# A change to a kernel

A Trainium2 kernel in Tile. Each change is traced through the code before it is run; then its result is given, and at the end why.

## The inputs

From the reference program:

~~~python
kernel_name = 'mk_hybrid_d1_jaxref_r8_02cb15'
~~~

The reference program's inputs, by name, type and shape:

~~~text
L0_attn_a_x: float32 [2, 1024, 256]
L0_attn_a_w_qkv: float32 [256, 288]
L0_attn_a_b_qkv: float32 [288]
L0_attn_a_w_fc: float32 [256, 256]
L0_attn_a_b_fc: float32 [256]
L0_attn_b_Wq: float32 [256, 256]
L0_attn_b_Wk: float32 [256, 256]
L0_attn_b_Wv: float32 [256, 256]
L0_attn_b_Wo: float32 [256, 256]
L0_ffn_w12: float32 [8, 256, 256]
L0_ffn_w3: float32 [8, 256, 128]
L0_ffn_router_w: float32 [8, 256]
L0_ffn_expert_bias: float32 [8]
L0_ffn_sw1: float32 [1024, 256]
L0_ffn_sw2: float32 [1024, 256]
L0_ffn_sw3: float32 [256, 1024]
~~~

## The kernel

This version passes the check below.

~~~python
from collections import deque
from contextlib import ExitStack
from functools import partial
import numpy as np
import concourse.bass as bass
import concourse.tile as tile
from concourse import mybir
from concourse.masks import make_identity
from concourse._compat import with_exitstack
F32 = mybir.dt.float32
I32 = mybir.dt.int32
AF = mybir.ActivationFunctionType
ALU = mybir.AluOpType
AX = mybir.AxisListType
P = 128
BATCH, SEQ, E = 2, 1024, 256
H, D = 16, 16
NG = 4
TB = 512
NTB = BATCH * SEQ // TB
NX, HS, HR = 8, 1024, 128
NS = HS // 128
NT = 2 * SEQ // 128 + NX - 1
EC = E // P
NEG = -1e30
R_SHIFT, R_LO, R_HI = 16, 17, 18
ENGINES = {
    mybir.EngineType.PE,
    mybir.EngineType.DVE,
    mybir.EngineType.Activation,
    mybir.EngineType.Pool,
    mybir.EngineType.SP,
}
SLOPES = [0.5 ** (h * 8.0 / H) for h in range(1, H + 1)]
@with_exitstack
def tile_block(ctx: ExitStack, tc: tile.TileContext, a: dict, out: bass.AP):
    nc = tc.nc
    const = ctx.enter_context(tc.tile_pool(name="const", bufs=1))
    lnp = ctx.enter_context(tc.tile_pool(name="ln", bufs=3))
    ap = ctx.enter_context(tc.tile_pool(name="attn", bufs=2))
    dp = ctx.enter_context(tc.tile_pool(name="attn_dr", bufs=2, space=bass.MemoryType.DRAM))
    fp = ctx.enter_context(tc.tile_pool(name="ffn", bufs=2))
    pool = ctx.enter_context(tc.tile_pool(name="psum", bufs=1, space=bass.MemoryType.PSUM))
    xs = []
    for tb in range(NTB):
        t = const.tile([P, TB // P, E], F32, tag=f"x{tb}", name=f"x{tb}")
        nc.sync.dma_start(t, a["x"][tb * TB : (tb + 1) * TB, :].rearrange("(t p) d -> p t d", p=P))
        xs.append(t)
    def load(name, shape, src, eng):
        t = const.tile(shape, F32, tag=name, name=name)
        eng.dma_start(t, src)
        return t
    def rows(ap):
        return ap.rearrange("(c p) n -> p c n", p=P)
    def attention_weights(s, eng):
        w = {}
        for n in ("wk", "wv"):
            src = a[f"{s}_{n}"]
            w[n] = load(f"{s}_{n}", [P, src.shape[0] // P, src.shape[1]], rows(src), eng)
        w["bias"] = load(f"{s}_bias", list(a[f"{s}_bias"].shape), a[f"{s}_bias"], eng)
        return w
    def load_over(w, n, eng):
        src = a[f"{'ab'[w]}_{n}"]
        t = const.tile([P, src.shape[0] // P, src.shape[1]], F32, tag=n, name=f"{'ab'[w]}_{n}")
        eng.dma_start(t, rows(src))
        ws[w][n] = t
    ws = [attention_weights("a", nc.scalar), None]
    load_over(0, "wq", nc.scalar)
    load_over(0, "wo", nc.scalar)
    bv = load("a_bv", [P, D], a["a_bv"].partition_broadcast(P), nc.scalar)
    bo = load("a_bo", [P, E], a["a_bo"].partition_broadcast(P), nc.scalar)
    nc.vector.tensor_scalar(ws[0]["bias"][:, 0:NG], ws[0]["bias"][:, 0:NG], D**-0.5, None, ALU.mult)
    w_r = load("router", [P, EC, NX], rows(a["router"]), nc.gpsimd)
    e_bias = load("ebias", [P, NX], a["ebias"].partition_broadcast(P), nc.gpsimd)
    w_3 = load("w3", [P, NS, E], a["w3"], nc.gpsimd)
    ws[1] = attention_weights("b", nc.gpsimd)
    ident = const.tile([P, P], F32, tag="ident", name="ident")
    make_identity(nc, ident)
    hidden_keys = const.tile([P, TB], F32, tag="hidden", name="hidden")
    nc.gpsimd.memset(hidden_keys, 0.0)
    nc.gpsimd.affine_select(
        out=hidden_keys[:, TB - P : TB],
        in_=hidden_keys[:, TB - P : TB],
        compare_op=ALU.is_ge,
        fill=NEG,
        base=0,
        pattern=[[-1, P]],
        channel_multiplier=1,
    )
    later_keys = const.tile([P, P], F32, tag="later", name="later")
    nc.gpsimd.memset(later_keys, 0.0)
    nc.gpsimd.affine_select(
        out=later_keys,
        in_=later_keys,
        compare_op=ALU.is_ge,
        fill=NEG,
        base=0,
        pattern=[[1, P]],
        channel_multiplier=-1,
    )
    lower = const.tile([P, NX, NX], F32, tag="lower", name="lower")
    nc.gpsimd.memset(lower, 1.0)
    nc.gpsimd.affine_select(
        out=lower, in_=lower, compare_op=ALU.is_gt, fill=0.0, base=0, pattern=[[1, NX], [-1, NX]], channel_multiplier=0
    )
    before = const.tile([P, P], F32, tag="before", name="before")
    nc.gpsimd.memset(before, 1.0)
    nc.gpsimd.affine_select(
        out=before, in_=before, compare_op=ALU.is_gt, fill=0.0, base=0, pattern=[[1, P]], channel_multiplier=-1
    )
    ones = const.tile([P, P], F32, tag="ones", name="ones")
    nc.gpsimd.memset(ones, 1.0)
    tile_at = const.tile([P, NT], F32, tag="tile_at", name="tile_at")
    nc.gpsimd.iota(tile_at, pattern=[[1, NT]], base=0, channel_multiplier=0, allow_small_or_imprecise_dtypes=True)
    row_at = const.tile([P, 1], F32, tag="row_at", name="row_at")
    nc.gpsimd.iota(row_at, pattern=[[0, 1]], base=0, channel_multiplier=1, allow_small_or_imprecise_dtypes=True)
    sorted_x = [dp.tile([NT * P, E], F32, tag=f"sx{i}", name=f"sx{i}", bufs=1) for i in range(2)]
    sorted_y = [dp.tile([NT * P, E], F32, tag=f"sy{i}", name=f"sy{i}", bufs=1) for i in range(2)]
    zeros = hidden_keys[:, 0:E]
    for t in sorted_x:
        nc.gpsimd.dma_start(t.rearrange("(j p) d -> p j d", p=P), zeros.unsqueeze(1).broadcast_to([P, NT, E]))
    nc.gpsimd.tensor_scalar(w_3, w_3, 0.5, None, ALU.mult)
    ps = [pool.tile([P, 2, 512], F32, tag=f"ps{i}", name=f"ps{i}") for i in range(4)]
    pairs, halves = deque(range(4)), []
    def one():
        if not halves:
            n, _ = two()
            halves.extend([(n, 0), (n, 1)])
        n, j = halves.pop(0)
        return (n, j), ps[n][:, j, :]
    def free_one(at):
        halves.insert(0, at)
        n = at[0]
        if (n, 0) in halves and (n, 1) in halves:
            halves.remove((n, 0))
            halves.remove((n, 1))
            pairs.append(n)
    turns_of = [0] * 4
    def two():
        n = pairs.popleft()
        turns_of[n] += 1
        return n, ps[n]
    def alone(at, ins):
        n, j = at
        own = ins.ins.engine
        key = f"bank{n}_{turns_of[n]}_"
        tc.add_to_no_dep_group(f"{key}{j}_{own}", ins.ins)
        for e in (mybir.EngineType.PE, mybir.EngineType.DVE, mybir.EngineType.Activation):
            if e != own:
                tc.declare_no_dep(ins.ins, group=f"{key}{1 - j}_{e}", reason="another bank of the pair")
    vector = deque()
    queue = deque()
    fill = deque()
    moves = deque()
    later = []
    def after(steps, f):
        later.append([steps, f])
    def chain(*steps):
        def run(i):
            steps[i][1]()
            if i + 1 < len(steps):
                steps[i + 1][0].append(partial(run, i + 1))
        steps[0][0].append(partial(run, 0))
    def layernorm_pieces(s, tb, xh):
        x = xs[tb]
        nt = TB // P
        st = lnp.tile([P, nt, 6], F32, tag="st", name=f"st{s}_{tb}")
        mv = lnp.tile([P, nt, 2], F32, tag="mv", name=f"mv{s}_{tb}")
        rstd = lnp.tile([P, nt], F32, tag="rstd", name=f"rstd{s}_{tb}")
        def stats(t):
            nc.vector.bn_stats(st[:, t, :], x[:, t, :])
            nc.vector.bn_aggr(mv[:, t, :], st[:, t, :])
        ve = lnp.tile([P, nt], F32, tag="ve", name=f"ve{s}_{tb}")
        tmp = lnp.tile([P, nt], F32, tag="tmp", name=f"tmp{s}_{tb}")
        def guess():
            nc.vector.tensor_scalar(ve, mv[:, :, 1], 1e-5, None, ALU.add)
            nc.vector.tensor_scalar(rstd.bitcast(I32), ve.bitcast(I32), 1, None, ALU.arith_shift_right)
            nc.vector.tensor_scalar(
                rstd.bitcast(I32), rstd.bitcast(I32), -1.0, float(0x5F3759DF), ALU.mult, ALU.add
            )
        def newton():
            nc.vector.scalar_tensor_tensor(tmp, ve, -0.5, rstd, ALU.mult, ALU.mult)
            nc.vector.tensor_tensor(tmp, tmp, rstd, ALU.mult)
            nc.vector.scalar_tensor_tensor(rstd, tmp, 1.5, rstd, ALU.add, ALU.mult)
        def apply(t):
            h = lnp.tile([P, E], F32, tag=f"xh{s % 2}", name=f"xh{s}_{tb}_{t}", bufs=8 if s % 2 else 4)
            nc.vector.tensor_scalar(
                h, x[:, t, :], mv[:, t, 0:1], rstd[:, t : t + 1], ALU.subtract, ALU.mult
            )
            xh.append(h)
        return [partial(stats, t) for t in range(nt)] + [guess, newton, newton, newton] + [partial(apply, t) for t in range(nt)]
    xts, xhs, turning = {}, {}, []
    def turn(s, tb, c, xh):
        if c == 0:
            xts[s, tb] = lnp.tile([P, EC, TB], F32, tag=f"xt{s % 2}", name=f"xt{s}_{tb}", bufs=1 + s % 2)
        xt = xts[s, tb]
        n, pt = one()
        for t in range(TB // P):
            alone(n, nc.tensor.transpose(pt[:, t * P : (t + 1) * P], xh[t][:, c * P : (c + 1) * P], ident))
        if c == 0:
            alone(n, nc.vector.tensor_copy(xt[:, c, :], pt))
        else:
            alone(n, nc.scalar.copy(xt[:, c, :], pt))
        free_one(n)
    def normalize(s, tb, then):
        xh = xhs[s, tb] = []
        def turns():
            todo = [partial(turn, s, tb, c, xh) for c in range(EC)] + [then]
            if s % 2:
                queue.extend(todo)
            else:
                turning.append(((s // 2, tb, 0), todo))
        vector.extend(layernorm_pieces(s, tb, xh) + [turns])
    LAG = 10
    units = [(w, tb, g4) for w in range(2) for tb in range(NTB) for g4 in range(NG)]
    qs, ks, vs, maxima = {}, {}, {}, {}
    def multi_query(w):
        return w == 0
    def key_tile(w, tb, g4):
        return ks[w, tb, 0 if multi_query(w) else g4]
    def queries(w, tb, g4):
        n, pq = one()
        for c in range(EC):
            alone(n, nc.tensor.matmul(
                pq,
                ws[w]["wq"][:, c, g4 * P : (g4 + 1) * P],
                xts[2 * w, tb][:, c, :],
                start=(c == 0),
                stop=(c == EC - 1),
            ))
        at = g4 if multi_query(w) else g4 * 2 + tb % 2
        q = ap.tile([P, TB], F32, tag="q", name=f"q{w}{tb}{g4}", bufs=5)
        qs[w, tb, g4] = q
        alone(n, nc.scalar.activation(q, pq, AF.Identity, bias=ws[w]["bias"][:, at : at + 1], scale=D**-0.5))
        free_one(n)
    def keys(w, tb, g4):
        n, pk = one()
        for c in range(EC):
            alone(n, nc.tensor.matmul(
                pk,
                ws[w]["wk"][:, c, g4 * P : (g4 + 1) * P],
                xts[2 * w, tb][:, c, :],
                start=(c == 0),
                stop=(c == EC - 1),
            ))
        k = ap.tile([P, TB], F32, tag="k", name=f"k{w}{tb}{g4}", bufs=9)
        ks[w, tb, g4] = k
        nb = ws[w]["bias"].shape[1]
        alone(n, nc.scalar.activation(k, pk, AF.Identity, bias=ws[w]["bias"][:, nb - 1 : nb]))
        free_one(n)
        if not multi_query(w):
            cols = slice(tb % 2 * TB, (tb % 2 + 1) * TB)
            for j, r in enumerate((R_LO, R_HI)):
                nc.gpsimd.dma_start(k[r:P:32, :], a["ramp"][j, cols].partition_broadcast(4))
    def values(w, tb, k0, vb, nh):
        nk = TB // P
        if k0 == 0:
            v = ap.tile([P, nk, nh, D + 1], F32, tag=f"v{w}", name=f"v{w}{tb}", bufs=3)
            nc.gpsimd.memset(v[:, :, :, D : D + 1], 1.0)
            vs[w, tb] = v
        v = vs[w, tb]
        n, pv = one()
        pv = pv[:, 0 : vb * nh * D].rearrange("p (k h d) -> p k h d", k=vb, d=D)
        for i in range(vb):
            kt = k0 + i
            for c in range(EC):
                alone(n, nc.tensor.matmul(
                    pv[:, i, :, :],
                    xts[2 * w, tb][:, c, kt * P : (kt + 1) * P],
                    ws[w]["wv"][:, c, :],
                    start=(c == 0),
                    stop=(c == EC - 1),
                ))
        if multi_query(w):
            alone(n, nc.vector.tensor_tensor(
                v[:, :, 0, 0:D], pv[:, :, 0, :], bv.unsqueeze(1).broadcast_to([P, nk, D]), ALU.add
            ))
        else:
            alone(n, nc.vector.tensor_copy(v[:, k0 : k0 + vb, :, 0:D], pv))
        free_one(n)
    def pieces(w, tb, g4):
        r = [partial(queries, w, tb, g4)]
        if not multi_query(w) or g4 == 0:
            r.append(partial(keys, w, tb, g4))
        if g4 == 0:
            nh = 1 if multi_query(w) else H
            vb = min(TB // P, TB // (nh * D))
            r += [partial(values, w, tb, k0, vb, nh) for k0 in range(0, TB // P, vb)]
        return r
    def heads(pr, lhs, l0, rhs, c0, c1):
        ns, pair = two()
        for j in range(2):
            r = slice((2 * pr + j) * 32, (2 * pr + j + 1) * 32)
            nc.tensor.matmul(pair[:, j, c0:c1], lhs[r, l0 : l0 + P], rhs[r, c0:c1], start=True, stop=True)
        return ns, pair
    def max_scores(n, t, ck, pr):
        w, tb, g4 = units[n]
        if t == ck == pr == 0:
            maxima[n] = (
                ap.tile([P, NG, TB // P], F32, tag="nm", name=f"nm{n}", bufs=3),
                ap.tile([P, NG, TB // P], F32, tag="mx", name=f"mx{n}", bufs=3),
            )
        wd = (t + 1) * P if ck == tb % 2 else TB
        return heads(pr, qs[w, tb, g4], t * P, key_tile(w, tb - tb % 2 + ck, g4), 0, wd)
    def max_read(n, t, ck, pr, ns, pair):
        w, tb, g4 = units[n]
        nm, mx = maxima[n]
        if ck == tb % 2:
            wd = (t + 1) * P
            for j in range(2):
                h = 2 * pr + j
                junk = ap.tile([P, TB], F32, tag="junk", name=f"junk{n}_{t}_{h}", bufs=1)
                nc.vector.tensor_tensor_reduce(
                    junk[:, 0:wd],
                    pair[:, j, 0:wd],
                    hidden_keys[:, TB - wd : TB],
                    -1.0,
                    -NEG,
                    ALU.add,
                    ALU.min,
                    nm[:, h, t : t + 1],
                )
        else:
            nc.vector.tensor_reduce(mx[:, 2 * pr : 2 * pr + 2, t], pair, AX.X, ALU.max, negate=True)
        pairs.append(ns)
    def max_end(n):
        w, tb, g4 = units[n]
        nm, mx = maxima.pop(n)
        if tb % 2 == 1:
            nc.vector.tensor_tensor(nm, nm, mx, ALU.min)
        bank, pm = one()
        pm = pm[0 : NG * 4, 0:P]
        alone(bank, nc.tensor.transpose(pm, nm.rearrange("p h t -> p (h t)"), ident))
        row = ap.tile([NG * 4, P], F32, tag="row", name=f"row{n}", bufs=2)
        alone(bank, nc.scalar.copy(row, pm))
        free_one(bank)
        nc.sync.dma_start(qs[w, tb, g4][R_SHIFT:P:32, :].rearrange("p (t i) -> p t i", i=P), row)
    def first_query(n, kb):
        return max(0, kb - 4 * (units[n][1] % 2)) * P
    def exp_scores(n, kb, pr):
        w, tb, g4 = units[n]
        k = key_tile(w, tb - tb % 2 + kb // 4, g4)
        return heads(pr, k, kb % 4 * P, qs[w, tb, g4], first_query(n, kb), TB)
    def exp_read(n, kb, pr, ns, pair, e):
        w, tb, g4 = units[n]
        c0 = first_query(n, kb)
        diagonal = kb >= 4 * (tb % 2)
        for j in range(2):
            if diagonal and not multi_query(w) and SLOPES[g4 * 4 + 2 * pr + j] * P > 80:
                blk = pair[:, j, c0 : c0 + P]
                nc.vector.tensor_tensor(blk, blk, later_keys, ALU.add)
        nc.scalar.activation(e[:, 2 * pr : 2 * pr + 2, c0:TB], pair[:, :, c0:TB], AF.Exp)
        pairs.append(ns)
        if diagonal:
            blk = e[:, 2 * pr : 2 * pr + 2, c0 : c0 + P]
            nc.gpsimd.affine_select(
                out=blk,
                in_=blk,
                compare_op=ALU.is_ge,
                fill=0.0,
                base=0,
                pattern=[[0, 2], [1, P]],
                channel_multiplier=-1,
            )
    parts = {}
    def weigh(n, k0, es):
        w, tb, g4 = units[n]
        v = vs[w, tb - tb % 2 + k0 // 4]
        bank, av = one()
        for i, e in enumerate(es):
            c0 = first_query(n, k0 + i)
            for g in range(4):
                alone(bank, nc.tensor.matmul(
                    av[g * 32 : g * 32 + D + 1, c0:TB],
                    v[:, i, 0 if multi_query(w) else g4 * 4 + g, :],
                    e[:, g, c0:TB],
                    start=(i == 0),
                    stop=(i == 3),
                ))
        if k0 == 0:
            u = ap.tile([P, TB], F32, tag="u", name=f"u{n}", bufs=2)
            alone(bank, nc.scalar.copy(u, av))
            parts[n] = u
        else:
            u = parts[n]
            alone(bank, nc.vector.tensor_tensor(u, u, av, ALU.add))
        free_one(bank)
        if k0 == 4 * (tb % 2):
            gather(n, parts.pop(n))
    outs, done = {}, {}
    def gather(n, u):
        w, tb, g4 = units[n]
        if g4 % 2 == 0:
            outs[w, tb] = (
                ap.tile([P, TB], F32, tag="uc", name=f"uc{n}", bufs=3),
                ap.tile([P, TB], F32, tag="rb", name=f"rb{n}", bufs=2),
            )
        uc, rb = outs[w, tb]
        den = ap.tile([P, 16], F32, tag="den", name=f"den{n}", bufs=2)
        p0 = (g4 % 2) * 64
        for g in range(4):
            nc.sync.dma_start(den[g * 32 : (g + 1) * 32, :], u[g * 32 + D : g * 32 + D + 1, :])
        for g in range(4):
            nc.sync.dma_start(uc[p0 + g * D : p0 + (g + 1) * D, :], u[g * 32 : g * 32 + D, :])
        after(2, partial(divide, n, den, uc, rb))
    def divide(n, den, uc, rb):
        w, tb, g4 = units[n]
        nc.vector.reciprocal(den, den)
        row = dp.tile([4, TB], F32, tag="dr", name=f"dr{n}", bufs=2)
        nc.sync.dma_start(row.rearrange("g (p c) -> (g p) c", c=16), den)
        p0 = (g4 % 2) * 64
        for g in range(4):
            nc.sync.dma_start(rb[p0 + g * D : p0 + (g + 1) * D, :], row[g, :].partition_broadcast(D))
        if g4 % 2 == 1:
            after(2, partial(multiply, n, uc, rb))
    def multiply(n, uc, rb):
        w, tb, g4 = units[n]
        nc.gpsimd.tensor_tensor(uc, uc, rb, ALU.mult)
        done.setdefault((w, tb), []).append(uc)
        if g4 == NG - 1:
            for t in range(0, TB // P, 2):
                queue.append(partial(project, w, tb, t))
            queue.append(partial(start_ffn, w, tb))
            if (w, tb) == (0, NTB - 1):
                queue.append(partial(load_over, 1, "wo", nc.sync))
    def project(w, tb, t0):
        n, po = one()
        po = po.rearrange("p (k d) -> p k d", k=2)
        for k in range(2):
            for g in range(2):
                alone(n, nc.tensor.matmul(
                    po[:, k, :],
                    done[w, tb][g][:, (t0 + k) * P : (t0 + k + 1) * P],
                    ws[w]["wo"][:, g, :],
                    start=(g == 0),
                    stop=(g == 1),
                ))
        x = xs[tb][:, t0 : t0 + 2, :]
        alone(n, nc.vector.tensor_tensor(x, x, po, ALU.add))
        free_one(n)
    picks, placed, scattered = {}, {}, set()
    def routing(ln, tb, then):
        xt = xts[ln, tb]
        nt = TB // P
        n = f"{ln}_{tb}"
        f, t0 = (ln // 2) * BATCH + tb // 2, tb % 2 * nt
        if t0 == 0:
            picks[f] = [fp.tile([P, 2 * nt, NX], F32, tag=x, name=f"{x}{f}", bufs=1) for x in ("p0", "p1", "cw")]
        m0, m1, cw = (x[:, t0 : t0 + nt, :] for x in picks[f])
        def small(x, shape):
            return fp.tile(shape, F32, tag=x, name=f"{x}{n}", bufs=1)
        sg, sel, rank, top = (small(x, [P, nt, NX]) for x in ("sg", "sel", "rank", "top"))
        tot = small("tot", [P, nt])
        full = [P, nt, NX, NX]
        gt, eq = small("gt", full), small("eq", full)
        other = sel.unsqueeze(2).broadcast_to(full)
        own = sel.unsqueeze(3).broadcast_to(full)
        def scores():
            bank, pr = one()
            pr = pr[:, 0 : nt * NX].rearrange("p (t e) -> p t e", e=NX)
            for t in range(nt):
                for c in range(EC):
                    mm = nc.tensor.matmul(
                        pr[:, t, :], xt[:, c, t * P : (t + 1) * P], w_r[:, c, :], start=(c == 0), stop=(c == EC - 1)
                    )
                    alone(bank, mm)
            alone(bank, nc.scalar.activation(sg, pr, AF.Tanh, scale=0.5))
            free_one(bank)
        def selection():
            nc.vector.tensor_scalar(sg, sg, 0.5, 0.5, ALU.mult, ALU.add)
            nc.vector.tensor_tensor(sel, sg, e_bias.unsqueeze(1).broadcast_to([P, nt, NX]), ALU.add)
        def better():
            nc.vector.tensor_tensor(gt, other, own, ALU.is_gt)
        def equal():
            nc.vector.tensor_tensor(eq, other, own, ALU.is_equal)
        def equal_before():
            nc.vector.tensor_tensor(eq, eq, lower.unsqueeze(1).broadcast_to(full), ALU.mult)
        def ranks():
            nc.vector.tensor_tensor(gt, gt, eq, ALU.add)
            nc.vector.tensor_reduce(rank, gt, AX.X, ALU.add)
        def best():
            nc.vector.tensor_scalar(m0, rank, 0.5, None, ALU.is_lt)
            nc.vector.tensor_scalar(m1, rank, 1.0, None, ALU.is_equal)
            nc.vector.scalar_tensor_tensor(top, rank, 1.5, sg, ALU.is_lt, ALU.mult)
        def shares():
            nc.vector.tensor_reduce(tot, top, AX.X, ALU.add)
            nc.vector.tensor_scalar(tot, tot, 1e-9, None, ALU.add)
            nc.vector.reciprocal(tot, tot)
            nc.vector.scalar_tensor_tensor(
                cw, top, 0.5, tot.unsqueeze(2).broadcast_to([P, nt, NX]), ALU.mult, ALU.mult
            )
        v = [(vector, x) for x in (selection, better, equal, equal_before, ranks, best, shares)]
        chain((queue, scores), *v, (queue, then))
    def places(f):
        nt = SEQ // P
        m0, m1, cw = picks.pop(f)
        def small(x, shape, dt=F32):
            return fp.tile(shape, dt, tag=x, name=f"{x}{f}", bufs=1)
        both, at = small("both", [P, nt, NX]), small("at", [P, nt, NX])
        counts = small("counts", [P, 2, nt, NX])
        count, tiles, first, end = (small(x, [P, NX]) for x in ("count", "tiles", "first", "end"))
        tiles_i = small("tiles_i", [P, NX], I32)
        part = small("part", [P, NX, NX])
        row = small("row", [P, 2, nt])
        past, expert = small("eq", [P, NT, NX]), small("expert", [P, NT])
        pos = fp.tile([P, 2, nt], I32, tag="pos", name=f"pos{f}", bufs=2)
        share = fp.tile([P, 2, nt], F32, tag="share", name=f"share{f}", bufs=2)
        wrow = fp.tile([P, NT], I32, tag="wrow", name=f"wrow{f}", bufs=2)
        placed[f] = pos, share, wrow
        def either():
            nc.vector.tensor_tensor(both, m0, m1, ALU.add)
        def counting():
            bank, pc = one()
            pc = pc[:, 0 : 2 * nt * NX]
            for k, lhs in enumerate((before, ones)):
                mm = nc.tensor.matmul(
                    pc[:, k * nt * NX : (k + 1) * nt * NX],
                    lhs,
                    both.rearrange("p t e -> p (t e)"),
                    start=True,
                    stop=True,
                )
                alone(bank, mm)
            alone(bank, nc.scalar.copy(counts.rearrange("p k t e -> p (k t e)"), pc))
            free_one(bank)
        def tiling():
            nc.vector.tensor_reduce(count, counts[:, 1, :, :].rearrange("p t e -> p e t"), AX.X, ALU.add)
            nc.vector.tensor_scalar(tiles_i, count, float(P - 1), None, ALU.add)
            nc.vector.tensor_scalar(tiles_i, tiles_i, 7, None, ALU.arith_shift_right)
            nc.vector.tensor_copy(tiles, tiles_i)
        def starts():
            nc.vector.tensor_tensor(part, lower, tiles.unsqueeze(1).broadcast_to([P, NX, NX]), ALU.mult)
            nc.vector.tensor_reduce(first, part, AX.X, ALU.add)
            nc.vector.tensor_tensor(end, first, tiles, ALU.add)
            nc.vector.tensor_scalar(at[:, 0, :], first, float(P), None, ALU.mult)
        def along(t0, t1):
            for t in range(t0, t1):
                nc.vector.tensor_tensor(at[:, t + 1, :], at[:, t, :], counts[:, 1, t, :], ALU.add)
        def within():
            nc.vector.tensor_tensor(at, at, counts[:, 0, :, :], ALU.add)
        def pick(m, what, to):
            nc.vector.tensor_tensor(both, m, what, ALU.mult)
            nc.vector.tensor_reduce(to, both, AX.X, ALU.add)
        def passed():
            nc.vector.tensor_copy(pos, row)
            nc.vector.tensor_tensor(
                past,
                tile_at.unsqueeze(2).broadcast_to([P, NT, NX]),
                end.unsqueeze(1).broadcast_to([P, NT, NX]),
                ALU.is_ge,
            )
        def weights():
            nc.vector.tensor_reduce(expert, past, AX.X, ALU.add)
            nc.vector.tensor_scalar(expert, expert, float(NX - 1), float(P), ALU.min, ALU.mult)
            nc.vector.tensor_scalar(wrow, expert, row_at[:, 0:1], None, ALU.add)
            for t in range(nt):
                moves.append(partial(scatter, f, t))
        v = [tiling, starts, partial(along, 0, 4), partial(along, 4, nt - 1), within]
        v += [partial(pick, m, at, row[:, k, :]) for k, m in enumerate((m0, m1))]
        v += [partial(pick, m, cw, share[:, k, :]) for k, m in enumerate((m0, m1))]
        v += [passed, weights]
        chain((vector, either), (queue, counting), *[(vector, x) for x in v])
    def by_row(ap):
        return bass.IndirectOffsetOnAxis(ap, 0)
    def scatter(f, t):
        pos = placed[f][0]
        h = xhs[(f // BATCH) * 2 + 1, f % BATCH * 2 + t // 4][t % 4]
        for k in range(2):
            d = nc.gpsimd.indirect_dma_start(sorted_x[f % 2], by_row(pos[:, k, t : t + 1]), h, None)
            tc.declare_no_dep(d.ins, group=f"scatter{f}", reason="rows of one writer each")
            tc.add_to_no_dep_group(f"scatter{f}", d.ins)
            nc.gpsimd.nop()
        if t == SEQ // P - 1:
            scattered.add(f)
            moves.append(partial(begin_routed, f))
    blocks = [(ln, tb, c) for ln in (1, 3) for tb in range(NTB) for c in range(NS)]
    loaded = {}
    def load_block(i):
        if i < len(blocks):
            w = fp.tile([P, EC, 2 * P], F32, tag="w12", name=f"w{i}", bufs=3)
            nc.sync.dma_start(w, a["w12"][i % NS])
            loaded[i] = w
    gates, hs = {}, {}
    def gate(i):
        ln, tb, c = blocks[i]
        load_block(i + 2)
        n, gu = two()
        for k in range(EC):
            mm = nc.tensor.matmul(
                gu[:, 0, :], loaded[i][:, k, 0:P], xts[ln, tb][:, k, :], start=(k == 0), stop=(k == EC - 1)
            )
            alone((n, 0), mm)
        h = fp.tile([P, TB], F32, tag="h", name=f"h{i}", bufs=5)
        alone((n, 0), nc.scalar.activation(h, gu[:, 0, :], AF.Tanh, scale=0.5))
        alone((n, 0), nc.vector.scalar_tensor_tensor(h, h, 1.0, gu[:, 0, :], ALU.add, ALU.mult))
        gates[i] = n, gu, h
    def linear(i):
        ln, tb, c = blocks[i]
        n, gu, h = gates.pop(i)
        w = loaded.pop(i)
        for k in range(EC):
            mm = nc.tensor.matmul(
                gu[:, 1, :], w[:, k, P : 2 * P], xts[ln, tb][:, k, :], start=(k == 0), stop=(k == EC - 1)
            )
            alone((n, 1), mm)
        alone((n, 1), nc.vector.tensor_tensor(h, h, gu[:, 1, :], ALU.mult))
        pairs.append(n)
        hs[i] = h
    def shared_out(i0, t0):
        ln, tb, c0 = blocks[i0]
        bank, po = one()
        po = po.rearrange("p (k d) -> p k d", k=2)
        for k in range(2):
            cols = slice((t0 + k) * P, (t0 + k + 1) * P)
            for i in range(4):
                alone(bank, nc.tensor.matmul(po[:, k, :], hs[i0 + i][:, cols], w_3[:, c0 + i, :], start=(i == 0), stop=(i == 3)))
        x = xs[tb][:, t0 : t0 + 2, :]
        alone(bank, nc.vector.tensor_tensor(x, x, po, ALU.add))
        free_one(bank)
    turned, tile_w, tile_h = {}, {}, {}
    def group(g):
        return range(2 * g, min(2 * g + 2, NT))
    def fetch_weights(f, g):
        wrow = placed[f][2]
        for j in group(g):
            w = fp.tile([P, 3 * E], F32, tag="wt", name=f"wt{f}_{j}", bufs=4)
            nc.gpsimd.indirect_dma_start(w, None, a["w_e"], by_row(wrow[:, j : j + 1]))
            tile_w[f, j] = w
    def fetch_tokens(f, g):
        n = len(group(g))
        if n:
            xr = fp.tile([P, 2, E], F32, tag="xr", name=f"xr{f}_{g}", bufs=2)
            j0 = 2 * g * P
            nc.sync.dma_start(
                xr[:, 0:n, :], sorted_x[f % 2][j0 : j0 + n * P, :].rearrange("(k p) d -> p k d", p=P)
            )
            turned[f, g] = xr
    def turn_tiles(f, g):
        if 2 * g >= NT:
            return
        xr = turned[f, g]
        n = len(group(g))
        bank, pt = one()
        pt = pt.rearrange("p (c k i) -> p c k i", c=EC, k=2)
        for k in range(n):
            for c in range(EC):
                alone(bank, nc.tensor.transpose(pt[:, c, k, :], xr[:, k, c * P : (c + 1) * P], ident))
        xt = fp.tile([P, EC, 2, P], F32, tag="xst", name=f"xst{f}_{g}", bufs=2)
        alone(bank, nc.vector.tensor_copy(xt[:, :, 0:n, :], pt[:, :, 0:n, :]))
        free_one(bank)
        turned[f, g] = xt
    def hidden_tiles(f, g):
        xt = turned.pop((f, g))
        n = len(group(g))
        bank, gu = one()
        gu = gu.rearrange("p (j k i) -> p j k i", j=2, k=2)
        for k, i in enumerate(group(g)):
            w = tile_w[f, i]
            for j in range(2):
                for c in range(EC):
                    cols = slice(c * E + j * P, c * E + (j + 1) * P)
                    mm = nc.tensor.matmul(
                        gu[:, j, k, :], w[:, cols], xt[:, c, k, :], start=(c == 0), stop=(c == EC - 1)
                    )
                    alone(bank, mm)
        h = fp.tile([P, 2, P], F32, tag="ht", name=f"ht{f}_{g}", bufs=2)
        alone(bank, nc.scalar.activation(h[:, 0:n, :], gu[:, 0, 0:n, :], AF.Tanh, scale=0.5))
        alone(
            bank,
            nc.vector.scalar_tensor_tensor(h[:, 0:n, :], h[:, 0:n, :], 1.0, gu[:, 0, 0:n, :], ALU.add, ALU.mult),
        )
        alone(bank, nc.vector.tensor_tensor(h[:, 0:n, :], h[:, 0:n, :], gu[:, 1, 0:n, :], ALU.mult))
        free_one(bank)
        tile_h[f, g] = h
    def out_tiles(f, g):
        h = tile_h.pop((f, g))
        n = len(group(g))
        bank, py = one()
        py = py.rearrange("p (k d) -> p k d", k=2)
        for k, i in enumerate(group(g)):
            w = tile_w.pop((f, i))
            alone(bank, nc.tensor.matmul(py[:, k, :], h[:, k, :], w[:, 2 * E : 3 * E], start=True, stop=True))
        y = fp.tile([P, 2, E], F32, tag="yt", name=f"yt{f}_{g}", bufs=1)
        alone(bank, nc.scalar.copy(y[:, 0:n, :], py[:, 0:n, :]))
        free_one(bank)
        j0 = 2 * g * P
        nc.sync.dma_start(
            sorted_y[f % 2][j0 : j0 + n * P, :].rearrange("(k p) d -> p k d", p=P), y[:, 0:n, :]
        )
    def collect(f, t):
        pos = placed[f][0]
        for k in range(2):
            y = fp.tile([P, E], F32, tag="yg", name=f"yg{f}_{t}_{k}", bufs=4)
            nc.gpsimd.indirect_dma_start(y, None, sorted_y[f % 2], by_row(pos[:, k, t : t + 1]))
            back[f, t, k] = y
    def combine(f, t):
        share = placed[f][1]
        tb = f % BATCH * 2 + t // 4
        x = xs[tb][:, t % 4, :]
        for k in range(2):
            nc.vector.scalar_tensor_tensor(x, back.pop((f, t, k)), share[:, k, t : t + 1], x, ALU.mult, ALU.add)
        if t % 4 == 3:
            part_done((f // BATCH) * 2 + 1, tb)
    back, done_parts = {}, {}
    def part_done(ln, tb):
        done_parts[ln, tb] = done_parts.get((ln, tb), 0) + 1
        if done_parts[ln, tb] == 2:
            if ln == 1:
                normalize(2, tb, partial(ready.add, (1, tb)))
            else:
                nc.sync.dma_start(out[tb * TB : (tb + 1) * TB, :].rearrange("(t p) d -> p t d", p=P), xs[tb])
    def collect_all(f):
        nt = SEQ // P
        for t in range(nt):
            moves.append(partial(collect, f, t))
            if t:
                moves.append(partial(combine, f, t - 1))
        moves.append(partial(combine, f, nt - 1))
    ready, waiting, shared_done = set(), [], set()
    def start_ffn(w, tb):
        waiting.append((2 * w + 1, tb))
    def next_ffn():
        if waiting:
            ln, tb = waiting[0]
            n = (ln // 2) * NTB + tb
            if n < 2 or (n - 2 in shared_done and n // 2 - 1 in scattered and not rest):
                waiting.pop(0)
                normalize(ln, tb, partial(ffn, ln, tb))
    def shared_pieces(ln, tb, c0):
        i0 = ((ln // 2) * NTB + tb) * NS
        r, late = [], []
        for c in range(c0, c0 + 4):
            r += [(1.7, partial(gate, i0 + c)), (1.7, partial(linear, i0 + c))]
        return r, [(3.4, partial(shared_out, i0 + c0, t)) for t in range(0, TB // P, 2)]
    def shared_end(ln, tb):
        shared_done.add((ln // 2) * NTB + tb)
        part_done(ln, tb)
    def ffn(ln, tb):
        f = (ln // 2) * BATCH + tb // 2
        if tb % 2 == 0:
            routing(ln, tb, lambda: None)
        else:
            routing(ln, tb, partial(places, f))
        h0, y0 = shared_pieces(ln, tb, 0)
        h1, y1 = shared_pieces(ln, tb, 4)
        y1.append((0.0, partial(shared_end, ln, tb)))
        if tb % 2 == 0:
            fill.extend(h0 + h1[:2] + y0 + h1[2:] + y1)
        elif f < 2 * BATCH - 1:
            fill.extend(h0 + h1[:2] + y0 + h1[2:] + y1)
            rest[f] = deque()
        else:
            fill.extend(h0 + h1[:2] + y0)
            rest[f] = deque(h1[2:] + y1)
    rest = {}
    def begin_routed(f):
        for g in range(2):
            fetch_weights(f, g)
            fetch_tokens(f, g)
        after(3, partial(routed, f, rest.pop(f)))
    def routed(f, between):
        def hide(g):
            turn_tiles(f, g + 1)
            fetch_tokens(f, g + 2)
            hidden_tiles(f, g)
        def put(g):
            out_tiles(f, g)
            fetch_weights(f, g + 2)
        fill.append((0.5, partial(turn_tiles, f, 0)))
        for g in range((NT + 1) // 2):
            fill.append((2.1, partial(hide, g)))
            if between:
                fill.append(between.popleft())
            fill.append((0.9, partial(put, g)))
        fill.extend(between)
        fill.append((0.0, partial(after, 2, partial(collect_all, f))))
    def added_bias(tb):
        nc.gpsimd.tensor_tensor(xs[tb], xs[tb], bo.unsqueeze(1).broadcast_to([P, TB // P, E]), ALU.add)
        ready.add((0, tb))
    max_steps, exp_steps = [], []
    for n, (w, tb, g4) in enumerate(units):
        max_steps += [(n, t, ck) for t in range(TB // P) for ck in range(tb % 2 + 1)]
        exp_steps += [(n, kb) for kb in range(4 * (tb % 2) + 4)]
    def prepare(n):
        queue.extend(pieces(*units[n]))
        if units[n] == (0, NTB - 1, NG - 1):
            queue.append(partial(load_over, 1, "wq", nc.sync))
        queue.append(partial(prepared.add, n))
    RATE = 1.5
    prepared, ended = set(), {}
    with tc.manual_schedule(engines=ENGINES):
        load_block(0)
        load_block(1)
        normalize(0, 0, partial(added_bias, 0))
        while vector:
            vector.popleft()()
        asked, normed = 0, 1
        ending, weighing, es = None, None, []
        im = ix = i = 0
        credit = 0.0
        total = len(max_steps)
        while ix < total or weighing or later or queue or vector or fill or waiting or moves:
            m = x = None
            if im < total and max_steps[im][0] in prepared:
                m = max_steps[im]
                im += 1
            lag = im - ix > LAG or im == total or not m
            if ix < im and lag and ended.get(exp_steps[ix][0], i) <= i - 2:
                x = exp_steps[ix]
                ix += 1
            for half in range(2):
                if m:
                    got = max_scores(*m, half)
                if x:
                    got_x = exp_scores(*x, 1 - half)
                if m:
                    max_read(*m, half, *got)
                if weighing:
                    weigh(*weighing)
                    weighing = None
                if x and half == 0:
                    es.append(ap.tile([P, 4, TB], F32, tag="e", name=f"e{ix}", bufs=4))
                if x:
                    exp_read(*x, 1 - half, *got_x, es[-1])
                if turning and asked < len(units) and turning[0][0] == units[asked]:
                    queue.extend(turning.pop(0)[1])
                cur = max_steps[im - 1][0] if im else -1
                if asked < len(units) and asked <= cur + 1 and units[asked][:2] in ready:
                    prepare(asked)
                    asked += 1
                if normed < NTB and cur >= 0 and units[cur][:2] == (0, normed - 1):
                    normalize(0, normed, partial(added_bias, normed))
                    normed += 1
                for _ in range(1 if m or x else 4):
                    if vector:
                        vector.popleft()()
                    if queue:
                        queue.popleft()()
                for _ in range(2 if m or x else 8):
                    if moves:
                        moves.popleft()()
                credit = min(credit + RATE, 2 * RATE)
                while fill and credit > 0:
                    cost, f = fill.popleft()
                    f()
                    credit -= cost
                if half == 1 and ending is not None:
                    max_end(ending)
                    ended[ending] = i
                    ending = None
                next_ffn()
            if x and x[1] % 4 == 3:
                weighing, es = (x[0], x[1] - 3, es), []
            if m and (im == total or max_steps[im][0] != m[0]):
                ending = m[0]
            for y in [y for y in later if y[0] <= 0]:
                later.remove(y)
                y[1]()
            for y in later:
                y[0] -= 1
            i += 1
        assert not es and len(pairs) == 4
def _heads_cols(w):
    r = np.zeros((w.shape[0], H, 32), np.float32)
    r[:, :, :D] = w.reshape(w.shape[0], H, D)
    return r.reshape(w.shape[0], H * 32)
def _arrays(i):
    i = {k: np.asarray(v) for k, v in i.items()}
    a = {}
    a["x"] = i["L0_attn_a_x"].reshape(BATCH * SEQ, E)
    w, bias = i["L0_attn_a_w_qkv"], i["L0_attn_a_b_qkv"]
    a["a_wq"] = _heads_cols(w[:, :E])
    wk = np.zeros((E, 4, 32), np.float32)
    wk[:, :, :D] = w[:, None, E : E + D]
    a["a_wk"] = wk.reshape(E, P)
    a["a_wv"] = w[:, E + D :]
    a["a_wo"] = i["L0_attn_a_w_fc"]
    a["a_bv"], a["a_bo"] = bias[E + D :], i["L0_attn_a_b_fc"]
    def quadrants(rows):
        return np.concatenate([rows, np.zeros((4, 32 - rows.shape[1]), np.float32)], 1).reshape(P)
    one = np.zeros((4, 32), np.float32)
    one[:, R_SHIFT] = 1.0
    cols = [quadrants(x) for x in bias[:E].reshape(NG, 4, D)]
    key = one.copy()
    key[:, :D] = bias[E : E + D]
    a["a_bias"] = np.stack([*cols, key.reshape(P)], 1)
    a["b_wq"] = _heads_cols(i["L0_attn_b_Wq"].T)
    a["b_wk"] = _heads_cols(i["L0_attn_b_Wk"].T)
    a["b_wv"] = i["L0_attn_b_Wv"].T
    a["b_wo"] = i["L0_attn_b_Wo"].T
    slope = np.array(SLOPES, np.float32).reshape(NG, 4)
    cols = np.zeros((NG, 2, 4, 32), np.float32)
    cols[:, 0, :, R_LO] = slope
    cols[:, 1, :, R_HI] = slope
    a["b_bias"] = np.concatenate([cols.reshape(-1, P).T, one.reshape(P, 1)], 1)
    pos = np.arange(SEQ)
    a["ramp"] = np.stack([pos - TB // 2, pos - TB - TB // 2]).astype(np.float32)
    a["router"] = i["L0_ffn_router_w"].T
    a["ebias"] = i["L0_ffn_expert_bias"]
    def gated(gate, lin):
        w = np.stack([gate, lin], 1).transpose(0, 3, 1, 2).reshape(-1, EC, P, 2 * P)
        return w.transpose(0, 2, 1, 3)
    a["w12"] = gated(i["L0_ffn_sw1"].reshape(NS, P, E), i["L0_ffn_sw2"].reshape(NS, P, E))
    a["w3"] = i["L0_ffn_sw3"].T.reshape(NS, P, E).transpose(1, 0, 2)
    w = gated(i["L0_ffn_w12"][:, :HR], i["L0_ffn_w12"][:, HR:]).reshape(NX, P, 2 * E)
    a["w_e"] = np.concatenate([w, i["L0_ffn_w3"].transpose(0, 2, 1)], 2).reshape(NX * P, 3 * E)
    return {k: np.ascontiguousarray(v) for k, v in a.items()}
def kernel(**inputs):
    import concourse.bacc as bacc
    from concourse.bass_utils import run_bass_kernel_spmd
    nc = bacc.Bacc("TRN2", target_bir_lowering=False, num_devices=1)
    arrays, args = {}, {}
    for name, v in _arrays(inputs).items():
        arrays[f"in_{name}_dram"] = v
        args[name] = nc.dram_tensor(f"in_{name}_dram", v.shape, mybir.dt.from_np(v.dtype), kind="ExternalInput").ap()
    out = nc.dram_tensor("out_0_dram", (BATCH * SEQ, E), F32, kind="ExternalOutput").ap()
    with tile.TileContext(nc) as tc:
        tile_block(tc, args, out)
    r = run_bass_kernel_spmd(nc, [arrays], core_ids=[0])
    return r.results[0]["out_0_dram"].reshape(BATCH, SEQ, E)
~~~

## The check

Each version is built for the chip and then run in the instruction-level simulator with its race detector on. The run must end, and the outputs must be finite and agree with the reference within bounds. A version can fail by a data race, a semaphore race, a deadlock, NaN or inf, wrong values, a read of memory that it has not written, or a refusal by the build. The simulator fills memory that was never written with NaN and refuses most reads of bytes that still belong to an earlier tile. Tile gives a tile its slot at its first write; tiles of one tag take their slots in the order in which the code first writes them, while other ready work may be reordered; a deadlock over slots is found when the kernel is built.

## Change 1, to the kernel above

~~~diff
--- before.py
+++ after.py
@@ -580,32 +580,28 @@
             w = fp.tile([P, EC, 2 * P], F32, tag="w12", name=f"w{i}", bufs=3)
             nc.sync.dma_start(w, a["w12"][i % NS])
             loaded[i] = w
-    gates, hs = {}, {}
+    hs = {}
     def gate(i):
         ln, tb, c = blocks[i]
         load_block(i + 2)
-        n, gu = two()
+        bank, pg = one()
         for k in range(EC):
-            mm = nc.tensor.matmul(
-                gu[:, 0, :], loaded[i][:, k, 0:P], xts[ln, tb][:, k, :], start=(k == 0), stop=(k == EC - 1)
-            )
-            alone((n, 0), mm)
+            mm = nc.tensor.matmul(pg, loaded[i][:, k, 0:P], xts[ln, tb][:, k, :], start=(k == 0), stop=(k == EC - 1))
+            alone(bank, mm)
         h = fp.tile([P, TB], F32, tag="h", name=f"h{i}", bufs=5)
-        alone((n, 0), nc.scalar.activation(h, gu[:, 0, :], AF.Tanh, scale=0.5))
-        alone((n, 0), nc.vector.scalar_tensor_tensor(h, h, 1.0, gu[:, 0, :], ALU.add, ALU.mult))
-        gates[i] = n, gu, h
+        alone(bank, nc.scalar.activation(h, pg, AF.Tanh, scale=0.5))
+        alone(bank, nc.vector.scalar_tensor_tensor(h, h, 1.0, pg, ALU.add, ALU.mult))
+        free_one(bank)
+        hs[i] = h
     def linear(i):
         ln, tb, c = blocks[i]
-        n, gu, h = gates.pop(i)
         w = loaded.pop(i)
+        bank, pl = one()
         for k in range(EC):
-            mm = nc.tensor.matmul(
-                gu[:, 1, :], w[:, k, P : 2 * P], xts[ln, tb][:, k, :], start=(k == 0), stop=(k == EC - 1)
-            )
-            alone((n, 1), mm)
-        alone((n, 1), nc.vector.tensor_tensor(h, h, gu[:, 1, :], ALU.mult))
-        pairs.append(n)
-        hs[i] = h
+            mm = nc.tensor.matmul(pl, w[:, k, P : 2 * P], xts[ln, tb][:, k, :], start=(k == 0), stop=(k == EC - 1))
+            alone(bank, mm)
+        alone(bank, nc.vector.tensor_tensor(hs[i], hs[i], pl, ALU.mult))
+        free_one(bank)
     def shared_out(i0, t0):
         ln, tb, c0 = blocks[i0]
         bank, po = one()
@@ -786,7 +782,7 @@
         if units[n] == (0, NTB - 1, NG - 1):
             queue.append(partial(load_over, 1, "wq", nc.sync))
         queue.append(partial(prepared.add, n))
-    RATE = 1.5
+    RATE = 1.3
     prepared, ended = set(), {}
     with tc.manual_schedule(engines=ENGINES):
         load_block(0)
@@ -808,20 +804,18 @@
             if ix < im and lag and ended.get(exp_steps[ix][0], i) <= i - 2:
                 x = exp_steps[ix]
                 ix += 1
+            got = [(max_scores(*m, half) if m else None, exp_scores(*x, 1 - half) if x else None) for half in range(2)]
+            if x:
+                es.append(ap.tile([P, 4, TB], F32, tag="e", name=f"e{ix}", bufs=4))
             for half in range(2):
+                if x:
+                    exp_read(*x, 1 - half, *got[half][1], es[-1])
                 if m:
-                    got = max_scores(*m, half)
-                if x:
-                    got_x = exp_scores(*x, 1 - half)
-                if m:
-                    max_read(*m, half, *got)
-                if weighing:
-                    weigh(*weighing)
-                    weighing = None
-                if x and half == 0:
-                    es.append(ap.tile([P, 4, TB], F32, tag="e", name=f"e{ix}", bufs=4))
-                if x:
-                    exp_read(*x, 1 - half, *got_x, es[-1])
+                    max_read(*m, half, *got[half][0])
+            if weighing:
+                weigh(*weighing)
+                weighing = None
+            for half in range(2):
                 if turning and asked < len(units) and turning[0][0] == units[asked]:
                     queue.extend(turning.pop(0)[1])
                 cur = max_steps[im - 1][0] if im else -1
~~~

### Trace

1. The diff, hunk by hunk.
 - `gate`: the pair from `two()` becomes one half from `one()`, freed at the end. `gates` goes, and `hs[i] = h` is set here. Touches PSUM tiles `ps0..ps3` and tag `h` (bufs=5).
 - `linear`: takes its own half from `one()`, multiplies into `hs[i]` and frees the half.
 - `RATE` goes from 1.5 to 1.3: pacing of `fill` only.
 - Main loop: the score matmuls of both halves are issued first in a list `got`. Then the `e` tile (tag `e`, bufs=4) is created, then `exp_read` and `max_read` run for both halves, then `weigh`. Fillers follow in a second `for half` loop.

2. `gate` and `linear`. Does any read find a bank freed too early? `gate` writes `pg`, reads it with Tanh on ScalarE and with `scalar_tensor_tensor` on VectorE, then calls `free_one(bank)`. `free_one` is only bookkeeping in the Python code; the next user of the same `ps` tile still gets its tracked dependency. The exemptions in `alone` name only half `1 - j` under the same `turns_of[n]`. A new `two()` raises that count, so a later turn is not exempt. Tanh and the VectorE read share half j, so they stay ordered. This closes.

3. `hs`. `linear` reads `hs[i]`, set by `gate(i)`, and `shared_pieces` emits gate(c) then linear(c). `shared_out` uses `hs[i0 + i]` for four blocks. With `h0 + h1[:2] + y0`, five blocks (0 to 4) are live when `y0` runs, and bufs=5 covers them, with block 4 finished by its `linear` before `y0`. No `gates` reference is left. This closes.

4. How many pairs does the new loop need? In a step with both `m` and `x`, the list comprehension calls `two()` four times: `max_scores` half 0, `exp_scores` 1, `max_scores` half 1, `exp_scores` 0. `pairs` has four members. Is it full at the top of each step? Every user of `one()` frees its half before returning, and `free_one` then returns the whole pair. `gate` used to hold a pair between calls, but no longer does. So four are free, four `popleft` calls succeed, and the deque is empty until the reads. The count closes.

5. Which pair does `weigh` then get? Name the four pops in order A (max, half 0), B (exp, half 0), C (max, half 1), D (exp, half 1). The read loop runs `exp_read` first, so `pairs.append(ns)` gives the order B, A, D, C. `weigh` calls `one()`; `halves` is empty, so `two()` pops B. The weigh matmuls therefore write a bank of pair B, which the first `exp_read` of the same step reads: `nc.scalar.activation(e[:, 2 * pr : 2 * pr + 2, c0:TB], pair[:, :, c0:TB], AF.Exp)`. That read has no `alone` exemption, so the matmul must wait for this activation.

6. The `e` slots. `ap.tile([P, 4, TB], F32, tag="e", name=f"e{ix}", bufs=4)` has four slots. `weighing` is set when `x[1] % 4 == 3`, and carries four `e` tiles. Trace kb 0, 1, 2, 3 of unit 0: e1 to e4 fill all four slots. They are read by `weigh`, which runs in a following step. `es` is then emptied.

 In the old order, the next step issued `weigh(*weighing)` before the fifth tile was made and written. In the new order, `es.append(...)` and both `exp_read` calls, which write e5, come before `weigh`. A slot is given at first write, so the question is whether e5 can get a slot before `weigh` has read e1.

7. It cannot. The e5 activation on ScalarE needs the slot of e1, and e1 is released only after its last readers, the `weigh` matmuls on TensorE with `e[:, g, c0:TB]` as the moving operand. Those come later in the code but on another engine, so this alone is a wait and not yet a cycle. TensorE holds the score matmuls of this step and then `weigh`, and it could go on if the bank for `av` were free.

8. Joined with step 5: with `m` and `x` both present, `av` lies in pair B. The `weigh` matmul waits for the e5 activation to finish reading B. That activation waits for e1's slot. e1's slot waits for the `weigh` matmuls. The cycle is closed between ScalarE and TensorE, and nothing else releases either side. The `manual_schedule` context covers all five engines, and its own ordering rules are not printed; but this cycle is made of data and slot dependencies, so no reordering of ready work removes it.

9. Could `m` be absent whenever `weighing` is pending along with an `x`? With `x` alone, only two pairs are popped. The other two stand at the front of `pairs`, so `weigh` takes one of those, last read in earlier steps, and e1 is freed. Such a step passes.

 If `x` is absent, no e5 is written and `weigh` also proceeds.

 So the cycle needs `m`, `x` and `weighing` together. In the steady state with LAG = 10, `im - ix > LAG` admits an `x` along with an `m`. For block 0 a unit has 4 max steps and 4 exp steps. When `m` is continuous, im = 11 brings exp index 0, im = 14 brings index 3 and sets `weighing`, and im = 15 brings index 4 (unit 1, kb 0) with an `m` of unit 3. Unit 1's max steps ended at index 7, so `max_end` ran long before, and `ended.get(...) <= i - 2` holds.

10. Does a gap in preparation avoid it in every unit? `prepare` is called once `asked <= cur + 1`, so the next unit's pieces enter the queue while the current one is in its max steps. Within a block, a unit needs `queries` and, at g4 == 0, `keys` and `values`. The two filler turns per step give about two queue items, so units of the same block follow without a gap, unless other queue items delay them. Block 1 units have 8 max and 8 exp steps, with `weighing` twice per unit (kb 3 and kb 7). Across 32 units there are 48 `weighing` events, so steps holding all three are met early and repeatedly.

11. Remaining places. The `max_read` tiles and the `junk` tile (bufs=1) are used in the same order by VectorE. `got` holds a tuple per half, and `exp_read(*x, 1 - half, *got[half][1], es[-1])` matches the head pair computed with `1 - half`. `weighing` holds the old list object, since `es` is rebound to `[]`, so the new append does not alter it. RATE only slows `fill`. The end assertion `not es and len(pairs) == 4` holds for the bookkeeping of step 4.

12. Weighing. The `gate`/`linear` rework closes, as does the pair count. The reordering in the main loop puts the first write of the fifth `e` tile ahead of the `weigh` that frees its slot, and puts `weigh` into the bank read by that same write. It is a cycle on any schedule that respects the dependencies, met around the first unit change in steady state. The forecast is a deadlock, most likely found while the kernel is built.

Verdict before the run: it deadlocks (chance of passing: 4 in 100).

### Result

The version deadlocked.

~~~text
DeadlockException: Deadlock detected!
Tile e5_523 (needed by I-524, InstActivation from kernel.py::352) is waiting for a slot of tag 'e' of pool 'attn' (bufs=4); all of that tag's slots are held by e1_413, e2_435, e3_458, e4_491.
If the tiles on a line above must be live at the same time, raise bufs= for their tag or give some of them another tag.
  line 911, in kernel: with tile.TileContext(nc) as tc:
~~~

## Trying a fix

Step 6 found it: `e5_523` wants a slot of tag 'e', bufs=4, while `e1_413` to `e4_491` await the later `weigh`. This repair puts `weigh` before that write; right after `got`, `pairs` can be empty, so here it goes before `got`. A fifth 8 KiB slot would overfill SBUF.

~~~diff
--- before.py
+++ after.py
@@ -805,4 +805,7 @@
                 x = exp_steps[ix]
                 ix += 1
+            if weighing:
+                weigh(*weighing)
+                weighing = None
             got = [(max_scores(*m, half) if m else None, exp_scores(*x, 1 - half) if x else None) for half in range(2)]
             if x:
@@ -813,7 +816,4 @@
                 if m:
                     max_read(*m, half, *got[half][0])
-            if weighing:
-                weigh(*weighing)
-                weighing = None
             for half in range(2):
                 if turning and asked < len(units) and turning[0][0] == units[asked]:
~~~

`weigh` now reads e1 to e4 before e5 is first written, and it takes and returns one pair while all four are free, so `got` still finds four. Batched score matmuls, `exp_read` first, the separate halves and RATE 1.3 stay. No SBUF is added. The remaining risk is that the changed pacing of `fill` hides a second slot cycle, for instance over `xh0` or `xt1`; slower filling tends to delay those writes, so a pass is likely. Chance of passing: 88 in 100.

The patched version passed the check.

The pass confirms that `weigh` ahead of `got` removes the deadlock, and no second fault showed; the patched version was not run on a chip. The patch cures the order itself. It gives up having this step's score matmuls in front of `weigh` in the code. The forecast's slot risk over `xh0` or `xt1` did not appear. The SBUF overfill was counted, not run. RATE 1.3 was not tested alone.

## Why change 1 failed

The case is decided by the rule that a tile takes its slot at its first write and that the slot comes free only after the tile's last use; the statement of the check gives the first half. The kernel before the change kept to it: `weigh(*weighing)` stood before the next `e` tile was made. Its `av` also went into a pair other than the one that the step's first `exp_read` then read, since that pair had been popped and not yet returned.

On a chip. The build stops while the instructions are being ordered, so no program exists and nothing reaches a chip.

The trace in hindsight. Steps 6 to 8 decided it. The message settles the tag, the four holders and the waiter; it does not show the pair taken by `weigh`, so the bank half of the cycle rests on the code. The patched version moves `weigh` ahead of both the slot request and the four pops, so its pass does not tell the two halves apart. One sentence of step 10 is too wide, without effect on the verdict: `keys` at g4 == 0 only holds for w = 0, since `if not multi_query(w) or g4 == 0:` calls `keys` for every unit of w = 1. The recounts of the four pops, the return order B, A, D, C, and the 48 `weighing` events over 32 units hold. Step 9's remark on a step with `x` alone ("Such a step passes") rests on unprinted rules of `manual_schedule` and was not run.

To carry over. When a change moves the consumer of a full set of rotating tiles to after the next tile's first write, count the tiles alive at that write against `bufs`, and check which PSUM pair the consumer then receives.
